# A change to a kernel

A Trainium2 kernel in Tile for eight cores. Each change is traced through the code before it is run; then its result is given, and at the end why.

## The inputs

From the reference program:

~~~python
kernel_name = 'mk_decoder_preln_d1_seqx_r4_a8357d'
~~~

The reference program's inputs, by name, type and shape, before any split over the cores:

~~~text
x: bfloat16 [32, 100, 256]
ctx_768: bfloat16 [32, 361, 192]
L0_attn_mu_x: bfloat16 [256]
L0_attn_W_x1: bfloat16 [160, 256]
L0_attn_W_x2: bfloat16 [256, 160]
L0_attn_x_bias: bfloat16 [5, 256]
L0_attn_W_r: bfloat16 [128, 256]
L0_attn_W_k: bfloat16 [128, 256]
L0_attn_W_v: bfloat16 [256, 256]
L0_attn_W_g: bfloat16 [256, 256]
L0_attn_A_w: bfloat16 [64, 256]
L0_attn_B_w: bfloat16 [128, 64]
L0_attn_b_w: bfloat16 [128]
L0_attn_bonus: bfloat16 [4, 32]
L0_attn_gn_weight: bfloat16 [256]
L0_attn_gn_bias: bfloat16 [256]
L0_attn_W_o: bfloat16 [256, 256]
L0_xattn_Wq: bfloat16 [256, 256]
L0_xattn_bq: bfloat16 [256]
L0_xattn_Wk: bfloat16 [192, 256]
L0_xattn_bk: bfloat16 [256]
L0_xattn_Wv: bfloat16 [192, 256]
L0_xattn_bv: bfloat16 [256]
L0_xattn_Wo: bfloat16 [256, 256]
L0_xattn_bo: bfloat16 [256]
L0_ffn_Wr: bfloat16 [8, 256]
L0_ffn_W1: bfloat16 [8, 1024, 256]
L0_ffn_W2: bfloat16 [8, 256, 512]
~~~

## The kernel

This version passes the check below. Parts that the changes do not touch are left out, as marked.

~~~python
import numpy as np
import ml_dtypes
import concourse.bass as bass
import concourse.tile as tile
from concourse import mybir
BF = mybir.dt.bfloat16
F32 = mybir.dt.float32
U16 = mybir.dt.uint16
ALU = mybir.AluOpType
ACT = mybir.ActivationFunctionType
AX = mybir.AxisListType
NB, T, D = 4, 100, 256
NT = NB * T
NKV = 361
KT = [(0, 128), (128, 128), (256, 105)]
LV = [128, 64, 32, 16, 8, 4]
def input_shard_spec():
    ax = ("core_a", "core_b", "hbm")
    return {"x": (ax, None, None), "ctx_768": (ax, None, None)}
def _decay_matrix():
    m = np.zeros((128, len(LV) * T), np.float32)
    for l, blk in enumerate(LV):
        c = blk // 2
        for t in range(T):
            mid = (t // blk) * blk + c
            if t >= mid:
                m[mid:t, l * T + t] = -1.0
            else:
                m[t + 1:min(mid, T), l * T + t] = -1.0
    return m.astype(ml_dtypes.bfloat16)
def _masks():
    s = (np.arange(128) % 32)[:, None]
    t = np.arange(32)[None, :]
    out = []
    for blk in (16, 8, 4):
        c = blk // 2
        out.append((s // blk == t // blk) & (s % blk < c) & (t % blk >= c))
    out.append((s // 2 == t // 2) & (s <= t))
    m = np.stack(out, 1)
    return m.reshape(128, 4 * 32)
# ... lines 41 to 71 left out
class VT:
    n = 0
    def __init__(self, pool, shape, dt, name, tag, bufs, psum):
        self.pool, self.shape, self.dt, self.name, self.tag, self.bufs, self.psum = pool, list(shape), dt, name, tag, bufs, psum
        self.F = int(np.prod(shape[1:]))
        self.idx = np.arange(shape[0] * self.F, dtype=np.int32).reshape(shape)
        self.acc, self.real, self.ops, self.live = [], None, [], False
        VT.n += 1
        self.order = VT.n
    def __getitem__(self, k):
        return FA(self, [], self.idx, self.dt)[k]
    def get(self):
        if self.real is None:
            self.real = self.pool.tile(self.shape, self.dt, name=self.name, tag=self.tag, bufs=self.bufs)
        return self.real
class FA:
    def __init__(self, vt, chain, idx, dt):
        self.vt, self.chain, self.idx, self.dt = vt, chain, idx, dt
    @property
    def shape(self):
        return self.idx.shape
    def _mk(self, c, idx, dt=None):
        return FA(self.vt, self.chain + [c], idx, dt or self.dt)
    def __getitem__(self, k):
        return self._mk(lambda a: a[k], self.idx[k])
    def rearrange(self, p, **kw):
        return self._mk(lambda a: a.rearrange(p, **kw), _rearr(self.idx, p, kw))
    def unsqueeze(self, d):
        return self._mk(lambda a: a.unsqueeze(d), np.expand_dims(self.idx, d))
    def broadcast_to(self, s):
        return self._mk(lambda a: a.broadcast_to(s), np.broadcast_to(self.idx, s))
    def bitcast(self, dt):
        return self._mk(lambda a: a.bitcast(dt), self.idx, dt)
    def get(self):
        a = self.vt.get()
        for c in self.chain:
            a = c(a)
        return a
    def region(self):
        v, F = self.idx, self.vt.F
        p0, p1 = int(v.flat[0]) // F, int(v[-1].flat[0]) // F
        m = np.zeros(F, bool)
        m[v[0].ravel() % F] = True
        return p0, p1, int.from_bytes(np.packbits(m).tobytes(), "big")
    def free(self):
        return int(np.prod(self.idx.shape[1:]))
class Pool_:
    def __init__(self, pool, bufs, psum=False):
        self.pool, self.bufs, self.psum = pool, bufs, psum
    def tile(self, shape, dt, name=None, tag=None, bufs=None):
        return VT(self.pool, shape, dt, name, tag or name, bufs or self.bufs, self.psum)
class Op:
    pass
class Rec:
    def __init__(self, tc, handles):
        self.dummy, self.fill0, self.slack, self.thr, self.extra, self.pace = None, 1000.0, 100.0, 3400.0, 2, 4200.0
        self.tc, self.ops, self.last, self.brk, self.bias, self.stage, self.handles = tc, [], None, False, 0, "", handles
    def eng(self, key, flex=False):
        return _Eng(self, key, self.handles[key], flex)
# ... lines 131 to 133 left out
        def fn(use):
            sc, bi = _g(scale), _g(bias)
            if use == "S":
                self.handles["S"].activation(out.get(), in_.get(), ACT.Identity, scale=sc, bias=bi)
            elif isinstance(scale, FA):
                self.handles["V"].tensor_scalar(out=out.get(), in0=in_.get(), scalar1=sc, scalar2=bi, op0=ALU.mult, op1=ALU.add)
            else:
                self.handles["V"].tensor_scalar(out=out.get(), in0=in_.get(), scalar1=bi, scalar2=None, op0=ALU.add)
        alts = {"V": 66.0 + n / (0.96 if in_.dt == F32 else 1.92) + 62.0 * v, "S": 51.0 + n / 1.2 + 93.0 * v}
        self.add("V", fn, [in_] + [q for q in (scale, bias) if isinstance(q, FA)], [out], alts["V"], 120.0, alts=alts)
    def copy(self, out, in_):
        n = out.free()
        def fn(use):
            if use == "S":
                self.handles["S"].copy(out=out.get(), in_=in_.get())
            else:
                self.handles["V"].tensor_copy(out=out.get(), in_=in_.get())
        self.add("V", fn, [in_], [out], 66.0 + n / 0.96, 110.0, alts={"V": 66.0 + n / (0.96 if in_.dt == F32 else 1.92), "S": 51.0 + n / 1.2})
    def collective(self, every, mine, cost=5000.0):
        def fn(use):
            ev, mg = every[:].get(), mine.get()
            with self.tc.collective(replica_groups=[list(range(8))], shared_outs=[ev], sems=1) as cc:
                (recv,) = cc.sems
                cc.remote_dma_broadcast_einops(ev, mg, remote_sem=recv, repeat="R p f -> S p R f")
                cc.wait_inc(recv, 16, acquire=[ev])
        self.add("G", fn, [mine], [every[:]], cost, 300.0)
# ... lines 160 to 186 left out
    def split(self):
        self.brk = True
    def run(self, seed=0):
        order = self.schedule(seed)
        self.emit(order)
# ... lines 192 to 215 left out
        def rate(t):
            k = tick(t)
            if cols.get(k - 1, 0) < self.thr:
                return 1.62
            return 1.0 if cols.get(k - 2, 0) >= self.thr else 0.82
        def count(s, c, w):
            for k in range(tick(s), tick(s + c) + 1):
                a, b = k * TK - PH, (k + 1) * TK - PH
                cols[k] = cols.get(k, 0) + w * max(0.0, min(b, s + c) - max(a, s)) / max(c, 1.0)
# ... lines 225 to 229 left out
        order = []
# ... lines 231 to 333 left out
    def restart(self):
        self.ops, self.last = [], None
    def in_order(self):
        with self.tc.nc.allow_low_precision(reason="bf16 operands of the next matmul"):
            for o in self.ops:
                for f in o.fns:
                    f(o.key)
    def emit(self, order):
        with self.tc.nc.allow_low_precision(reason="bf16 operands of the next matmul"), self.tc.manual_schedule():
            for o in order:
                for _ in range(o.fill):
                    d = self.dummy.get()
                    if o.ftile.dt == F32:
                        self.handles["PE"].matmul(o.ftile.get()[:, 0:256], d[:, 0:128], d[:, :].unsqueeze(1).broadcast_to([128, 2, 128]), start=True, stop=True)
                    else:
                        self.handles["PE"].transpose(o.ftile.get()[:, 0:128], d[:, 0:128], d[:, 0:128])
                for f in o.fns:
                    f(o.use)
    def slot_key(self, t):
        return t.tag
    def reserve(self, k):
        return 2 if k == "p1" else 0
def _g(a):
    return a.get() if isinstance(a, FA) else a
class _Eng:
    def __init__(self, rec, key, handle, flex=False):
        self.rec, self.key, self.h, self.flex = rec, key, handle, flex
    def __getattr__(self, name):
        def call(*args, **kw):
            return self.rec_op(name, args, kw)
        return call
    def rec_op(self, name, args, kw):
        pos = list(args)
        W, R = [], []
# ... lines 368 to 381 left out
        ps = any(a.vt.psum for a in W + R)
# ... lines 383 to 390 left out
        elif key == "PE":
# ... lines 392 to 395 left out
            cost = max(26.0, n * 0.52 + 2)
            if "tile_position" in kw:
                cost = n * 0.52 / kw.get("conc", 4)
                kw.pop("conc", None)
            lat = 250.0
            K = pos[1].shape[0]
            up = lambda v: 32 if v <= 32 else (64 if v <= 64 else 128)
            cfg = (up(K), up(pos[1].free()))
            w = n * K / 128 * (0.25 if "tile_position" in kw and W[0].shape[0] <= 32 else 1.0)
        elif key == "S":
            cost, lat = (51.0 if ps else 93.0) + n / 1.2 + 93.0 * sum(isinstance(kw.get(q), FA) for q in ("scale", "bias")), 130.0
            f = pos[2] if name == "activation" else None
            tab = "silu" if f == ACT.Silu else ("exp" if f in (ACT.Exp, ACT.Square) else None)
        elif key == "V":
            rate = 0.96
# ... lines 411 to 424 left out
        def fn(use):
            getattr(self.rec.handles[use], name)(*[_g(a) for a in pos], **{k: _g(a) for k, a in kw.items()})
        if self.flex:
            alts = {"V": cost, "G": 184.0 + n * 1.8}
        return self.rec.add(key, fn, R, W, cost, lat, dma=dma, tab=tab, alts=alts, w=w, cfg=cfg)
def kernel(tc, ins, outs):
    nc = tc.nc
    out = outs[0]
    rec = Rec(tc, {"V": nc.vector, "S": nc.scalar, "G": nc.gpsimd, "PE": nc.tensor, "SP": nc.sync})
    V, S, G, PE, SY = (rec.eng(k) for k in ("V", "S", "G", "PE", "SP"))
    cp = lambda out, in_: rec.copy(out, in_)
    VG = rec.eng("V", flex=True)
    XG = (V, VG)
    JB = 3000
    GB_ = 5000
    PB = 2
    GR = [(0, 2), (2, 2)]
    NL = len(LV) * T
    eye = np.eye(128, dtype=np.float32)
    hm = np.zeros((128, 2), np.float32)
    hm[:, 0] = ((np.arange(128) // 16) % 2 == 0) * 0.25
    hm[:, 1] = ((np.arange(128) // 16) % 2 == 1) * 0.25
    CC = 128 + 128 + 2 + NL + 16
    one_d = nc.inline_tensor(np.ones((1, NB * NKV), np.float32).astype(ml_dtypes.bfloat16), name="c_one")
    const_d = nc.inline_tensor(np.concatenate([eye, _masks().astype(np.float32), hm, _decay_matrix().astype(np.float32),
                                           np.eye(4, dtype=np.float32).reshape(1, 16).repeat(128, 0)], 1)
                               .astype(ml_dtypes.bfloat16), name="c_all")
    with tc.tile_pool(name="w", bufs=1) as wp_, tc.tile_pool(name="a", bufs=1) as aa_, \
            tc.tile_pool(name="r", bufs=2) as rp_, \
            tc.tile_pool(name="ps", bufs=8, space=bass.MemoryType.PSUM) as pp_:
        wp, ap_, rp, pp = Pool_(wp_, 1), Pool_(aa_, 1), Pool_(rp_, 2), Pool_(pp_, 8, True)
        def ps(dt=F32, name="pt"):
            return pp.tile([128, 512 if dt == F32 else 1024], dt, tag="p1", name=name)
        mul = lambda o, a, b: V.tensor_tensor(out=o, in0=a, in1=b, op=ALU.mult)
        dum = wp.tile([128, 128], BF, name="dum")
        V.memset(dum[:], 0.0)
        rec.dummy = dum
        mhalf = wp.tile([T, 8], F32, name="mhalf")
        V.memset(mhalf[:], -0.5)
        x_sb = wp.tile([T, NB, D], BF, name="x_sb")
        xv = ins["x"].rearrange("b t c -> t b c")
        cst = wp.tile([128, CC], BF, name="cst")
        vrow = wp.tile([32, 128], BF, name="vrow")
        V.memset(vrow[:], 0.0)
        wx2n = wp.tile([128, 2, 160], BF, name="wx2n")
        bwn = wp.tile([128, 64], BF, name="bwn")
        bwT = wp.tile([65, 128], BF, name="bwT")
        ctx_n = wp.tile([128, NB, 3, 192], BF, name="ctx_n")
        wk1 = wp.tile([96, D], BF, name="wk1")
        wk2 = wp.tile([97, D], BF, name="wk2")
        wv1 = wp.tile([96, D], BF, name="wv1")
        wv2 = wp.tile([97, D], BF, name="wv2")
        wq = wp.tile([128, 2, D], BF, name="wq")
        wo = wp.tile([128, 2, D], BF, name="wo")
        bo = wp.tile([T, D], BF, name="bo")
        wrn = wp.tile([8, D], BF, name="wrn")
# ... lines 481 to 483 left out
        decay = cst[:, 258:258 + NL]
        r2 = lambda k: ins[k].rearrange("(k p) -> k p", p=128)
        row = lambda k: ins[k].rearrange("(o c) -> o c", o=1)
        def tload(name, rows, cols, src=None):
            t = wp.tile([128, cols // 128, rows], BF, name="T" + name)
            SY.dma_start_transpose(out=t[:], in_=ins[name][:, :] if src is None else src)
            return t
        if True:
            SY.dma_start(out=x_sb[:], in_=xv)
            wx1T = tload("L0_attn_W_x1", 160, 256)
            wx2T = tload("L0_attn_W_x2", 256, 128, src=ins["L0_attn_W_x2"][:, 0:128])
            awT = tload("L0_attn_A_w", 64, 256)
            wrT = tload("L0_attn_W_r", 128, 256)
            wkT = tload("L0_attn_W_k", 128, 256)
            wvT = tload("L0_attn_W_v", 256, 256)
            wgT = tload("L0_attn_W_g", 256, 256)
            woT = tload("L0_attn_W_o", 256, 256)
            SY.dma_start(out=wq[:], in_=ins["L0_xattn_Wq"].rearrange("(k p) c -> p k c", p=128))
            SY.dma_start(out=wo[:], in_=ins["L0_xattn_Wo"].rearrange("(k p) c -> p k c", p=128))
            SY.dma_start(out=bo[:], in_=row("L0_xattn_bo").broadcast_to([T, D]))
            SY.dma_start(out=wrn[:], in_=ins["L0_ffn_Wr"][:, :])
            W1T, W2T = [], []
            for e in range(8):
                t1 = wp.tile([128, 2, 1024], BF, name="W1T%d" % e)
                SY.dma_start_transpose(out=t1[:], in_=ins["L0_ffn_W1"][e])
                W1T.append(t1)
                t2 = wp.tile([128, 4, 256], BF, name="W2T%d" % e)
                SY.dma_start_transpose(out=t2[:], in_=ins["L0_ffn_W2"][e])
                W2T.append(t2)
        S.dma_start(out=cst[:], in_=const_d[:, :])
        S.dma_start(out=wx2n[:], in_=ins["L0_attn_W_x2"].rearrange("(k p) c -> p k c", p=128))
        S.dma_start(out=bwn[:], in_=ins["L0_attn_B_w"][:, :])
        for i in range(2):
            S.dma_start(out=ctx_n[:, :, i, :], in_=ins["ctx_768"][:, i * 128:(i + 1) * 128, :].rearrange("b p c -> p b c"))
        xT = wp.tile([128, 2, NB, T + 1], BF, name="xT")
        V.memset(xT[:, :, :, 0:1], 0.0)
        KQ = wp.tile([128, NB, 2, 7, 128], BF, name="KQ")
        ind = wp.tile([128, 4, 32], BF, name="ind")
        V.tensor_copy(out=ind[:].rearrange("p c (a b) -> p c a b", b=4),
                      in_=cst[:, 858:874].rearrange("p (c b) -> p c b", b=4).unsqueeze(2).broadcast_to([128, 4, 8, 4]))
        SB = wp.tile([128, 4, 128], BF, name="SB")
        for c in range(4):
            G.tensor_copy(out=SB[:, c].rearrange("p (g r) -> p g r", r=32),
                          in_=cst[:, 0:128].rearrange("p (g r) -> p g r", r=32)[:, :, c:c + 1].broadcast_to([128, 4, 32]))
        ctxT1 = wp.tile([96, NB, NKV], BF, name="ctxT1")
        ctxT2 = wp.tile([97, NB, NKV], BF, name="ctxT2")
        SY.dma_start(out=ctxT2[96:97, :, :].rearrange("p b k -> p (b k)"), in_=one_d[:, :])
        wt = wp.tile([65, NT], BF, name="wt")
        SY.dma_start(out=wt[64:65, :], in_=one_d[:, 0:NT])
        mine = wp.tile([128, NB * D], BF, name="mine")
        def ln_stats(src, b0, nb):
            st = rp.tile([T, nb, 6], F32, name="st", bufs=PB)
            mv = rp.tile([T, nb, 2], F32, name="mv", bufs=PB)
            rs = rp.tile([T, nb], F32, name="rs", bufs=PB)
            for j in range(nb):
                V.bn_stats(out=st[:, j, :], in_=src[:, b0 + j, :])
                V.bn_aggr(out=mv[:, j, :], in_=st[:, j, :])
            V.tensor_scalar(out=rs[:], in0=mv[:, :, 1], scalar1=1e-5, scalar2=None, op0=ALU.add)
            G.tensor_tensor(out=rs[:], in0=rs[:], in1=mhalf[:, 0:nb], op=ALU.pow)
            return mv, rs
        def ln_T(src, b0, nb, dst, off, mv, rs):
            xn = rp.tile([T, nb, D], BF, name="xn", bufs=2)
            for j in range(nb):
                V.tensor_scalar(out=xn[:, j, :], in0=src[:, b0 + j, :], scalar1=mv[:, j, 0:1], scalar2=rs[:, j:j + 1],
                                op0=ALU.subtract, op1=ALU.mult)
            pt = ps(BF)
            for k in range(2):
                for j in range(nb):
                    c = (nb * k + j) * T
                    PE.transpose(pt[:, c:c + T], xn[:, j, k * 128:(k + 1) * 128], ident[0:T, 0:T])
            cp(out=dst[:, :, b0:b0 + nb, off:off + T], in_=pt[:, 0:2 * nb * T].rearrange("p (k b t) -> p k b t", k=2, b=nb))
        st1 = []
        if True:
            G.dma_start(out=vrow[0:2, :], in_=r2("L0_attn_mu_x"))
            G.dma_start(out=vrow[2:12, :], in_=ins["L0_attn_x_bias"].rearrange("n (k p) -> (n k) p", p=128))
            st1.append(ln_stats(x_sb, *GR[0]))
            G.dma_start(out=vrow[12:13, :], in_=ins["L0_attn_bonus"].rearrange("(o h) k -> o (h k)", o=1))
            G.dma_start(out=vrow[13:15, :], in_=r2("L0_attn_gn_weight"))
            G.dma_start(out=vrow[15:17, :], in_=r2("L0_attn_gn_bias"))
# ... lines 563 to 567 left out
            for w1_, w2_, n, bn in ((wk1, wk2, "L0_xattn_Wk", "L0_xattn_bk"), (wv1, wv2, "L0_xattn_Wv", "L0_xattn_bv")):
                G.dma_start(out=w1_[:], in_=ins[n][0:96, :])
                G.dma_start(out=w2_[0:96, :], in_=ins[n][96:192, :])
                G.dma_start(out=w2_[96:97, :], in_=row(bn))
            for b0, nb in GR:
                for q, l0, l1, c0, c1 in ((0, 0, 1, 64, T), (1, 0, 1, 0, 64), (0, 2, 3, 0, 96), (1, 2, 3, 0, 96), (1, 3, 7, T, 128)):
                    G.memset(KQ[:, b0:b0 + nb, q, l0:l1, c0:c1], 0.0)
            G.memset(mine[96:128, :], 0.0)
        ln_T(x_sb, *GR[0], xT, 1, *st1[0])
        vec = wp.tile([128, 32], F32, name="vec")
        hmask = wp.tile([128, 2], F32, name="hmask")
        gnh = wp.tile([128, 4], F32, name="gnh")
        wx2Tb = wp.tile([32, 256], BF, name="wx2Tb")
        wrt = wp.tile([128, 2, 8], BF, name="wrt")
# ... lines 582 to 590 left out
        V.tensor_copy(out=hmask[:], in_=cst[:, 256:258])
        V.tensor_scalar(out=gnh[:], in0=vec[:, 13:17], scalar1=0.5, scalar2=None, op0=ALU.mult)
        bqm = wp.tile([128, 2, 2], F32, name="bqm")
        V.tensor_tensor(out=bqm[:], in0=vec[:, 17:19].unsqueeze(2).broadcast_to([128, 2, 2]), in1=hmask[:].unsqueeze(1).broadcast_to([128, 2, 2]), op=ALU.mult)
        wmu = wp.tile([128, 2, 160], BF, name="wmu")
        wmm = wp.tile([128, 2, 160], BF, name="wmm")
        for k in range(2):
            V.tensor_scalar(out=wmu[:, k, :], in0=wx1T[:, k, :], scalar1=vec[:, k:k + 1], scalar2=None, op0=ALU.mult)
        V.tensor_tensor(out=wmm[:], in0=wx1T[:], in1=wmu[:], op=ALU.subtract)
        vs = wp.tile([128, 2, 4], F32, name="vs")
        wvc = wp.tile([128, 2, 256], BF, name="wvc")
        A = ap_.tile([T, 4, NB, T], BF, name="A")
        x1 = ap_.tile([T, NB, D], F32, name="x1")
        x1b = ap_.tile([T, NB, D], F32, name="x1b")
        h4 = lambda a: a.rearrange("p k (h v) -> p k h v", h=4)
        def phase1(b0, nb):
            W = nb * T
            rt = lambda shape, dt, name: rp.tile(shape, dt, name=name, bufs=PB)
            KS, QS = (KQ[:, b0:b0 + nb, q].rearrange("p b l t -> p l b t") for q in range(2))
            x0 = lambda k: xT[:, k, b0:b0 + nb, 1:T + 1]
            xs_ = lambda k: xT[:, k, b0:b0 + nb, 0:T]
            v4 = lambda a: a.rearrange("p k (b t) -> p k b t", b=nb)
            delta = rt([128, 2, W], BF, "delta")
            V.tensor_tensor(out=v4(delta[:]), in0=xT[:, :, b0:b0 + nb, 0:T], in1=xT[:, :, b0:b0 + nb, 1:T + 1], op=ALU.subtract)
            zp = ps()
            for j, (c0, cn) in enumerate(((0, 128), (128, 32))):
                n = 0
                for k in range(2):
                    for wmat, rhs in ((wmm, x0(k)), (wmu, xs_(k))):
                        PE.matmul(zp[0:cn, j * W:j * W + W], wmat[:, k, c0:c0 + cn], rhs, start=(n == 0), stop=(n == 3))
                        n += 1
            z0 = rt([128, W], BF, "z0")
            z1 = rt([32, W], BF, "z1")
            S.activation(z0[:], zp[:, 0:W], ACT.Tanh)
            S.activation(z1[:], zp[0:32, W:2 * W], ACT.Tanh)
            dm = {}
            def mixed(n):
                mp = ps()
                rec.split()
# ... lines 630 to 636 left out
                if n in (2, 3, 4):
                    for m in range(2):
                        rec.affine(t[:, m, :], mp[:, m * W:m * W + W], 1.0, vec[:, 2 + 2 * n + m:3 + 2 * n + m])
                    mul(t[:], t[:], delta[:])
                else:
                    for m in range(2):
                        V.scalar_tensor_tensor(out=t[:, m, :], in0=mp[:, m * W:m * W + W], scalar=vec[:, 2 + 2 * n + m:3 + 2 * n + m],
                                               in1=delta[:, m, :], op0=ALU.add, op1=ALU.mult)
                VG.tensor_tensor(out=v4(t[:]), in0=v4(t[:]), in1=xT[:, :, b0:b0 + nb, 1:T + 1], op=ALU.add)
                dm[n] = t
            def proj_T(outp, wT, n, c0, cn):
                for k in range(2):
                    PE.matmul(outp, wT[:, k, c0:c0 + cn], dm[n][:, k, :], start=(k == 0), stop=(k == 1))
# ... lines 650 to 653 left out
            mixed(2)
            S.activation(wt[0:64, b0 * T:b0 * T + W], wpp[0:64, 0:W], ACT.Tanh)
            lw = ps()
            for j in range(nb):
                PE.matmul(lw[0:T, j * 128:(j + 1) * 128], wt[:, (b0 + j) * T:(b0 + j + 1) * T], bwT[:, :], start=True, stop=True)
            w_sb = rt([T, nb, 128], BF, "w_sb")
            S.activation(w_sb[:].rearrange("p b k -> p (b k)"), lw[0:T, 0:nb * 128], ACT.Exp)
            rk = ps()
            rec.split()
            proj_T(rk[:, 0:W], wrT, 0, 0, 128)
            proj_T(rk[:, W:2 * W], wkT, 2, 0, 128)
            E = rt([128, 6, nb, T], BF, "E")
            for jl in range(2):
                for j in range(nb):
                    ep = ps()
                    rec.split()
                    PE.matmul(ep[:, 0:300], w_sb[:, j, :], decay[0:T, jl * 300:(jl + 1) * 300], start=True, stop=True)
                    S.activation(E[:, 3 * jl:3 * jl + 3, j, :], ep[:, 0:300].rearrange("p (l t) -> p l t", l=3), ACT.Exp)
            qk = rt([128, 2, nb, T], BF, "qk")
            cp(out=qk[:].rearrange("p a b t -> p (a b t)"), in_=rk[:, 0:2 * W])
            q_bf, k_bf = qk[:, 0], qk[:, 1]
            u = vec[:, 12:13]
            VG.tensor_scalar(out=QS[:, 6, :, 0:T:2], in0=q_bf[:, :, 0:T:2], scalar1=u, scalar2=None, op0=ALU.mult)
            VG.tensor_copy(out=QS[:, 6, :, 1:T:2], in_=q_bf[:, :, 1:T:2])
            VG.tensor_scalar(out=KS[:, 6, :, 1:T:2], in0=k_bf[:, :, 1:T:2], scalar1=u, scalar2=None, op0=ALU.mult)
            VG.tensor_copy(out=KS[:, 6, :, 0:T:2], in_=k_bf[:, :, 0:T:2])
            for l, lo, w in ((0, 64, 36), (1, 32, 32), (1, 96, 4)):
                mul(QS[:, l, :, lo:lo + w], q_bf[:, :, lo:lo + w], E[:, l, :, lo:lo + w])
            for l, lo, w in ((0, 0, 64), (1, 0, 32), (1, 64, 32)):
                mul(KS[:, l, :, lo:lo + w], k_bf[:, :, lo:lo + w], E[:, l, :, lo:lo + w])
            g32 = lambda a, o: a[:, :, 0:96].rearrange("p b (n s) -> p b n s", s=32)[:, :, :, o:o + 16]
            mul(g32(QS[:, 2], 16), g32(q_bf, 16), g32(E[:, 2], 16))
            mul(g32(KS[:, 2], 0), g32(k_bf, 0), g32(E[:, 2], 0))
            bc = lambda a: a.unsqueeze(1).broadcast_to([128, 3, nb, T])
            mul(QS[:, 3:6, :, 0:T], bc(q_bf), E[:, 3:6])
            mul(KS[:, 3:6, :, 0:T], bc(k_bf), E[:, 3:6])
            mixed(3)
            if b0 == 0:
                V.tensor_reduce(out=vs[:], in_=h4(wvT[:]), axis=AX.X, op=ALU.add)
                V.tensor_scalar(out=vs[:], in0=vs[:], scalar1=1.0 / 64, scalar2=None, op0=ALU.mult)
                V.tensor_tensor(out=h4(wvc[:]), in0=h4(wvT[:]), in1=vs[:].unsqueeze(3).broadcast_to([128, 2, 4, 64]), op=ALU.subtract)
            vp = ps()
            rec.split()
            for j in range(nb):
                for k in range(2):
                    PE.matmul(vp[0:T, j * 256:(j + 1) * 256], dm[3][:, k, j * T:(j + 1) * T], wvc[:, k, :], start=(k == 0), stop=(k == 1))
            v_sb = rt([T, nb, D], BF, "v_sb")
            cp(out=v_sb[:].rearrange("p b c -> p (b c)"), in_=vp[0:T, 0:nb * D])
            mixed(4)
            gp = ps()
            rec.split()
            for m in range(2):
                proj_T(gp[:, m * W:m * W + W], wgT, 4, m * 128, 128)
            sg = rt([128, 2 * W], BF, "sg")
            th = rt([128, 2 * W], BF, "th")
            S.activation(th[:], gp[:, 0:2 * W], ACT.Tanh, scale=0.5)
            V.scalar_tensor_tensor(out=sg[:], in0=th[:], scalar=1.0, in1=gp[:, 0:2 * W], op0=ALU.add, op1=ALU.mult)
            on = rt([T, nb, D], BF, "on")
            DC, DW = 2 * T, 32 * nb
            pts = [ps() for h in range(4)]
            hs = lambda h: slice(32 * h, 32 * h + 32)
            rec.split()
            for j in range(nb):
                for h in range(4):
                    PE.matmul(pts[h][0:T, j * T:(j + 1) * T], KS[hs(h), 0, j, 0:T], QS[hs(h), 0, j, 0:T],
                              start=(j == 0), stop=False, tile_position=(32 * h, 0), skip_group_check=True)
            for j in range(nb):
                for r, c, w in ((0, 32, 32), (64, 96, 4)):
                    for h in range(4):
                        PE.matmul(pts[h][r:r + 32, j * T + c:j * T + c + w], KS[hs(h), 1, j, r:r + 32], QS[hs(h), 1, j, c:c + w],
                                  start=False, stop=False, tile_position=(32 * h, r), skip_group_check=True)
                for i in range(3):
                    for h in range(4):
                        PE.matmul(pts[h][32 * i:32 * i + 32, j * T + 32 * i:j * T + 32 * i + 32], KS[hs(h), 2, j, 32 * i:32 * i + 32],
                                  QS[hs(h), 2, j, 32 * i:32 * i + 32],
                                  start=False, stop=True, tile_position=(32 * h, 32 * i), skip_group_check=True)
                for lv in range(4):
                    for i in range(4 if lv >= 2 else 3):
                        w = 32 if i < 3 else 4
                        for h in range(4):
                            c = DC + lv * DW + j * 32
                            PE.matmul(pts[h][32 * i:32 * i + w, c:c + 32], KS[hs(h), 3 + lv, j, 32 * i:32 * i + w],
                                      QS[hs(h), 3 + lv, j, 32 * i:32 * i + 32],
                                      start=False, stop=True, tile_position=(32 * h, 32 * i), skip_group_check=True)
            Dg = rt([128, 4, nb, 32], BF, "Dg")
            for h in range(4):
                cp(A[:, h, b0:b0 + nb, :], pts[h][0:T, 0:W].rearrange("p (b t) -> p b t", b=nb))
                for lv in (2, 3, 0, 1):
                    r = T if lv >= 2 else 96
                    src = pts[h][0:r, DC + lv * DW:DC + (lv + 1) * DW].rearrange("p (b t) -> p b t", b=nb)
                    mk = (maskb if lv == 2 else maski)[0:r, lv, :].unsqueeze(1).broadcast_to([r, nb, 32])
                    if lv == 2:
                        V.tensor_tensor(out=Dg[0:r, h], in0=src, in1=mk, op=ALU.mult)
                    else:
                        V.copy_predicated(out=Dg[0:r, h], mask=mk, data=src)
            for i in range(4):
                n = 32 if i < 3 else 4
                av = A[32 * i:32 * i + n, :, b0:b0 + nb, 32 * i:32 * i + n]
                V.tensor_tensor(out=av, in0=av, in1=Dg[32 * i:32 * i + n, :, :, 0:n], op=ALU.add)
            op_ = ps()
            for j in range(nb):
                for h in range(4):
                    PE.matmul(op_[0:T, j * 256 + 64 * h:j * 256 + 64 * h + 64], A[:, h, b0 + j, :], v_sb[:, j, 64 * h:64 * h + 64],
                              start=True, stop=True)
            sq = rp.tile([T, nb * 256], BF, name="sq", bufs=2)
            S.activation(sq[:], op_[0:T, 0:nb * 256], ACT.Square)
            var = rt([T, 4 * nb], F32, "var")
            V.tensor_reduce(out=var[:], in_=sq[:].rearrange("p (h v) -> p h v", v=64), axis=AX.X, op=ALU.add)
            V.tensor_scalar(out=var[:], in0=var[:], scalar1=1.0 / 64, scalar2=1e-5, op0=ALU.mult, op1=ALU.add)
            G.tensor_tensor(out=var[:], in0=var[:], in1=mhalf[:, 0:4 * nb], op=ALU.pow)
            V.tensor_tensor(out=on[:].rearrange("p b (h v) -> p (b h) v", h=4), in0=op_[0:T, 0:nb * 256].rearrange("p (h v) -> p h v", v=64),
                            in1=var[:].unsqueeze(2).broadcast_to([T, 4 * nb, 64]), op=ALU.mult)
            ot = ps(BF)
            for m in range(2):
# ... lines 768 to 771 left out
            for m in range(2):
                rec.affine(ao[:, m, :], ot[:, m * W:m * W + W], gnh[:, m:m + 1], gnh[:, 2 + m:3 + m])
            mul(ao[:].rearrange("p m w -> p (m w)"), ao[:].rearrange("p m w -> p (m w)"), sg[:])
            xp = ps()
            for j in range(nb):
                for m in range(2):
                    PE.matmul(xp[0:T, j * 256:(j + 1) * 256], ao[:, m, j * T:(j + 1) * T], woT[:, m, :], start=(m == 0), stop=(m == 1))
            V.tensor_tensor(out=x1[:, b0:b0 + nb, :].rearrange("p b c -> p (b c)"), in0=xp[0:T, 0:nb * 256],
                            in1=x_sb[:, b0:b0 + nb, :].rearrange("p b c -> p (b c)"), op=ALU.add)
            G.tensor_tensor(out=x1b[:, b0:b0 + nb, :], in0=x1[:, b0:b0 + nb, :], in1=bo[:].unsqueeze(1).broadcast_to([T, nb, D]), op=ALU.add)
        kT = ap_.tile([128, 2, NB, NKV], BF, name="kT")
        v2 = ap_.tile([128, NB, 3, D], BF, name="v2")
        def kvprep(b):
# ... lines 785 to 790 left out
            for m in range(2):
# ... lines 792 to 794 left out
                if m == 0:
                    cp(out=kT[:, m, b, :], in_=kp[:, 0:NKV])
                else:
                    cp(out=kT[:, m, b, :], in_=kp[:, 0:NKV])
            va, vb = ps(), ps()
            for i, (o, n) in enumerate(KT):
# ... lines 801 to 805 left out
        woj = wp.tile([128, 2, 2, D], BF, name="woj")
        def wo_prep():
            for m in range(2):
                for j in range(2):
                    VG.tensor_scalar(out=woj[:, m, j, :], in0=wo[:, m, :], scalar1=hmask[:, j:j + 1], scalar2=4.0, op0=ALU.mult, op1=ALU.mult)
            pr = ps(BF)
            for k in range(2):
                PE.transpose(pr[:, 8 * k:8 * k + 8], wrn[:, k * 128:(k + 1) * 128], ident[0:8, 0:8])
            cp(out=wrt[:].rearrange("p a b -> p (a b)"), in_=pr[:, 0:16])
        x2T = ap_.tile([128, 2, NB, T], BF, name="x2T")
        x2 = x1b
        Rall = wp.tile([128, NB, T], BF, name="Rall")
        Q2s = {}
        def phase2(b0, nb):
            W = nb * T
            mv, rs = ln_stats(x1, b0, nb)
            ln_T(x1, b0, nb, x2T, 0, mv, rs)
            Q2 = rp.tile([128, 2, 2, W], BF, name="Q2", bufs=len(GR))
            for j in range(nb):
                Q2s[b0 + j] = Q2[:, :, :, j * T:(j + 1) * T]
            qp = ps()
            for m in range(2):
                for k in range(2):
                    PE.matmul(qp[:, m * W:m * W + W], wq[:, k, m * 128:(m + 1) * 128], x2T[:, k, b0:b0 + nb, :],
                              start=(k == 0), stop=(k == 1))
                for j in range(2):
                    rec.affine(Q2[:, m, j, :], qp[:, m * W:m * W + W], hmask[:, j:j + 1], bqm[:, m, j:j + 1])
            steps = [(j, i) for j in range(nb) for i in range(3)]
            Ps, avs = {}, {}
            def scores(j, i):
                b = b0 + j
                o, n = KT[i]
                P = rp.tile([128, 4, 2, 200], BF, name="P", bufs=3)
                Ps[j, i] = P
                for g0 in (0, 2):
                    scs = {gi: ps() for gi in (g0, g0 + 1)}
                    rec.split()
                    for m in range(2):
                        for gi in (g0, g0 + 1):
                            PE.matmul(scs[gi][0:n, m * 200:(m + 1) * 200], kT[32 * gi:32 * gi + 32, m, b, o:o + n],
                                      Q2[32 * gi:32 * gi + 32, m, :, j * T:(j + 1) * T], start=True, stop=True, tile_position=(32 * gi, 0), conc=2)
                    for gi in (g0, g0 + 1):
                        S.activation(P[0:n, gi].rearrange("p m c -> p (m c)"), scs[gi][0:n, 0:400], ACT.Exp)
            def pv_(j, i):
                b = b0 + j
                o, n = KT[i]
                if i == 0:
                    avs[j] = (ps(), ps())
                av, sm = avs[j]
                rec.split()
                P = Ps.pop((j, i))
                for m in range(2):
                    for gi in range(4):
                        PE.matmul(av[32 * gi:32 * gi + 32, m * 200:(m + 1) * 200], v2[0:n, b, i, 128 * m + 32 * gi:128 * m + 32 * gi + 32],
                                  P[0:n, gi, m, :], start=(i == 0 and m == 0), stop=(i == 2), tile_position=(0, 32 * gi), skip_group_check=True)
                for q in range(4):
                    for gi in range(4):
                        PE.matmul(sm[32 * gi:32 * gi + 32, 0:T], ind[0:n, q, :], P[0:n, gi, q // 2, (q % 2) * T:(q % 2 + 1) * T],
                                  start=(i == 0 and q == 0), stop=(i == 2 and q == 3), tile_position=(0, 32 * gi), skip_group_check=True)
                if i == 2:
                    R = Rall[:, b, :]
                    V.reciprocal(out=R, in_=sm[:, 0:T])
                    rb = ps()
                    for c in range(4):
                        PE.matmul(rb[:, c * T:c * T + T], SB[:, c, :], R, start=True, stop=True)
                    avs_ = rp.tile([128, 400], BF, name="avs")
                    cp(avs_[:], av[:, 0:400])
                    TT = rp.tile([128, 2, 2, T], BF, name="TT")
                    mul(TT[:].rearrange("p m j t -> p (m j t)"), rb[:, 0:400], avs_[:])
                    yp = ps()
                    n_ = 0
                    for m in range(2):
                        for jj in range(2):
                            PE.matmul(yp[0:T, 0:256], TT[:, m, jj, :], woj[:, m, jj, :], start=(n_ == 0), stop=(n_ == 3))
                            n_ += 1
                    V.tensor_tensor(out=x2[:, b, :], in0=yp[0:T, 0:256], in1=x1b[:, b, :], op=ALU.add)
            base = rec.bias
            for n_, st_ in enumerate(steps):
                rec.bias = base + JB * st_[0]
                scores(*st_)
                if n_ > 0:
                    rec.bias = base + JB * steps[n_ - 1][0]
                    pv_(*steps[n_ - 1])
            pv_(*steps[-1])
        x3T = ap_.tile([128, 2, NB, T], BF, name="x3T")
        everys = [wp.tile([128, 8, 2 * D], BF, name="every0", tag="KQ"), ap_.tile([128, 8, D], BF, name="every1"), ap_.tile([128, 8, D], BF, name="every2")]
        ov = out.rearrange("(r b) t c -> t r b c", r=8)
        def phase3(b, via_tanh):
            st = rp.tile([T, 6], F32, name="st3")
            mv = rp.tile([T, 2], F32, name="mv3")
            rs = rp.tile([T, 1], F32, name="rs3")
            V.bn_stats(out=st[:], in_=x2[:, b, :])
            V.bn_aggr(out=mv[:], in_=st[:])
            V.tensor_scalar(out=rs[:], in0=mv[:, 1:2], scalar1=1e-5, scalar2=None, op0=ALU.add)
            G.tensor_tensor(out=rs[:], in0=rs[:], in1=mhalf[:, 0:1], op=ALU.pow)
            xn = rp.tile([T, D], BF, name="xn3")
            V.tensor_scalar(out=xn[:], in0=x2[:, b, :], scalar1=mv[:, 0:1], scalar2=rs[:, 0:1], op0=ALU.subtract, op1=ALU.mult)
            xf = rp.tile([T, D], F32, name="xf", bufs=1)
            VG.tensor_scalar(out=xf[:], in0=x2[:, b, :], scalar1=mv[:, 0:1], scalar2=rs[:, 0:1], op0=ALU.subtract, op1=ALU.mult)
            xl = rp.tile([T, D], BF, name="xl", bufs=1)
            VG.tensor_tensor(out=xl[:], in0=xf[:], in1=xn[:], op=ALU.subtract)
            pt = ps(BF)
            for k in range(2):
                PE.transpose(pt[:, k * T:k * T + T], xn[:, k * 128:(k + 1) * 128], ident[0:T, 0:T])
            cp(out=x3T[:, :, b, :], in_=pt[:, 0:2 * T].rearrange("p (k t) -> p k t", k=2))
            rec.split()
            pl = ps(BF)
            for k in range(2):
                PE.transpose(pl[:, k * T:k * T + T], xl[:, k * 128:(k + 1) * 128], ident[0:T, 0:T])
            x3l = rp.tile([128, 2, T], BF, name="x3l", bufs=1)
            cp(out=x3l[:], in_=pl[:, 0:2 * T].rearrange("p (k t) -> p k t", k=2))
            lp = ps()
            for k in range(4):
                PE.matmul(lp[0:T, 0:8], x3T[:, k, b, :] if k < 2 else x3l[:, k - 2, :], wrt[:, k % 2, :], start=(k == 0), stop=(k == 3))
            lg = rp.tile([T, 8], F32, name="lg")
            cp(out=lg[:], in_=lp[0:T, 0:8])
            mx = rp.tile([T, 8], F32, name="mx")
            V.max(out=mx[:], in_=lg[:])
            ms = rp.tile([T, 1], F32, name="ms")
            V.tensor_scalar(out=ms[:], in0=mx[:, 0:1], scalar1=mx[:, 1:2], scalar2=-0.5, op0=ALU.add, op1=ALU.mult)
            ex = rp.tile([T, 8], F32, name="ex")
            S.activation(ex[:], lg[:], ACT.Tanh, bias=ms[:, 0:1])
            ge = rp.tile([T, 8], F32, name="ge")
            V.tensor_scalar(out=ge[:], in0=lg[:], scalar1=mx[:, 1:2], scalar2=0.25 if via_tanh else 0.5, op0=ALU.is_ge, op1=ALU.mult)
            gt = rp.tile([T, 8], BF, name="gt")
            V.scalar_tensor_tensor(out=gt[:], in0=ex[:], scalar=1.0, in1=ge[:], op0=ALU.add, op1=ALU.mult)
            GB = rp.tile([128, 8, T], BF, name="GB", bufs=2)
            for e2 in range(2):
                gb = ps()
                for j in range(4):
                    PE.matmul(gb[:, j * T:j * T + T], gt[:, 4 * e2 + j:4 * e2 + j + 1].broadcast_to([T, 128]), ident[0:T, 0:T], start=True, stop=True)
                cp(out=GB[:, 4 * e2:4 * e2 + 4, :].rearrange("p e t -> p (e t)"), in_=gb[:, 0:400])
            xgs = [rp.tile([128, 2, T], BF, name="xg", bufs=6) for e in range(8)]
            for e in range(8):
                XG[e % 2].tensor_tensor(out=xgs[e][:], in0=x3T[:, :, b, :], in1=GB[:, e, :].unsqueeze(1).broadcast_to([128, 2, T]), op=ALU.mult)
            acc = ps(name="acc")
            for e in range(8):
                at = rp.tile([128, 4, T], BF, name="at", bufs=3)
# ... lines 944 to 952 left out
                if via_tanh:
                    si = rp.tile([128, 400], F32, name="si", bufs=3)
                    S.activation(si[:], hg[:, 0:400], ACT.Tanh, scale=0.5)
                    V.scalar_tensor_tensor(out=si[:], in0=si[:], scalar=1.0, in1=hg[:, 0:400], op0=ALU.add, op1=ALU.mult)
                else:
                    si = rp.tile([128, 400], BF, name="sj", tag="si", bufs=3)
                    S.activation(si[:], hg[:, 0:400], ACT.Silu)
                V.tensor_tensor(out=at[:].rearrange("p f t -> p (f t)"), in0=hv[:, 0:400], in1=si[:], op=ALU.mult)
                for m in range(2):
                    for f in range(4):
                        PE.matmul(acc[:, m * T:m * T + T], W2T[e][:, f, m * 128:(m + 1) * 128], at[:, f, :],
                                  start=(e == 0 and f == 0 and m == 0), stop=(e == 7 and f == 3), skip_group_check=True)
            yT = rp.tile([128, 2, T], BF, name="yT")
# ... lines 966 to 968 left out
            for m in range(2):
                PE.transpose(yt[0:T, m * 128:m * 128 + 128], yT[:, m, :], ident)
            V.tensor_tensor(out=mine[0:T, b * D:(b + 1) * D], in0=yt[0:T, 0:256], in1=x2[:, b, :], op=ALU.add)
            if b == 0:
                return
# ... lines 974 to 981 left out
        fl = wp.tile([128, 8], BF, name="fl")
        efl = wp.tile([128, 8, 8], BF, name="efl")
        one1 = wp.tile([128, 1], BF, name="one1")
        G.memset(one1[:], 1.0)
        bad = wp.tile([1, 1], mybir.dt.int32, name="bad")
        def check():
            okr = rp.tile([128, 1], F32, name="okr")
            okt = rp.tile([128, NT], BF, name="okt", tag="E", bufs=PB)
            rf = Rall[:].rearrange("p b t -> p (b t)")
            V.tensor_scalar(out=okt[:], in0=rf, scalar1=1e-30, scalar2=None, op0=ALU.is_ge)
            V.scalar_tensor_tensor(out=okt[:], in0=rf, scalar=1e20, in1=okt[:], op0=ALU.is_le, op1=ALU.mult)
            V.tensor_reduce(out=okr[:], in_=okt[:], axis=AX.X, op=ALU.min)
            V.tensor_copy(out=fl[:], in_=okr[:].broadcast_to([128, 8]))
            rec.collective(efl, fl[:], 4000.0)
            fs = ps()
            PE.matmul(fs[0:1, 0:64], one1[:], efl[:].rearrange("p r f -> p (r f)"), start=True, stop=True)
            fm = rp.tile([1, 1], F32, name="fm")
            V.tensor_reduce(out=fm[:], in_=fs[0:1, 0:64], axis=AX.X, op=ALU.min)
            V.tensor_scalar(out=bad[:], in0=fm[:], scalar1=127.5, scalar2=None, op0=ALU.is_lt)
        def safe_attention(b):
            G.tensor_tensor(out=x2[:, b, :], in0=x1[:, b, :], in1=bo[:], op=ALU.add)
            y = rp.tile([T, D], BF, name="ys", tag="on", bufs=PB)
            for h in range(16):
                m, gi, par = h // 8, (h % 8) // 2, h % 2
                sc = ps()
                PE.matmul(sc[0:T, 0:NKV], Q2s[b][32 * gi:32 * gi + 32, m, par, :], kT[32 * gi:32 * gi + 32, m, b, :],
                          start=True, stop=True, tile_position=(32 * gi, 0))
                s1 = rp.tile([T, NKV], F32, name="s1", tag="E", bufs=PB)
                V.tensor_scalar(out=s1[:], in0=sc[0:T, 0:NKV], scalar1=10000.0, scalar2=-10000.0, op0=ALU.min, op1=ALU.max)
                nm = rp.tile([T, 2], F32, name="nm", tag="lg")
                V.tensor_reduce(out=nm[:, 0:1], in_=s1[:], axis=AX.X, op=ALU.max)
                V.tensor_scalar(out=nm[:, 0:1], in0=nm[:, 0:1], scalar1=-1.0, scalar2=None, op0=ALU.mult)
                p = rp.tile([T, NKV], BF, name="pn", tag="P", bufs=3)
                S.activation(p[:], s1[:], ACT.Exp, bias=nm[:, 0:1])
                V.tensor_reduce(out=nm[:, 1:2], in_=p[:], axis=AX.X, op=ALU.add)
                V.reciprocal(out=nm[:, 1:2], in_=nm[:, 1:2])
# ... lines 1018 to 1020 left out
                pT = rp.tile([128, 3, T], BF, name="pT", tag="P", bufs=3)
# ... lines 1022 to 1024 left out
                for i, (o, n) in enumerate(KT):
                    PE.matmul(op[0:T, 0:16], pT[0:n, i, :], v2[0:n, b, i, 16 * h:16 * h + 16], start=(i == 0), stop=(i == 2))
                V.tensor_scalar(out=y[:, 16 * h:16 * h + 16], in0=op[0:T, 0:16], scalar1=nm[:, 1:2], scalar2=None, op0=ALU.mult)
            tp = ps(BF)
            for m in range(2):
                PE.transpose(tp[:, m * T:m * T + T], y[:, m * 128:(m + 1) * 128], ident[0:T, 0:T])
            yT = rp.tile([128, 2, T], BF, name="yTs", tag="ao", bufs=PB)
            V.tensor_copy(out=yT[:].rearrange("p m t -> p (m t)"), in_=tp[:, 0:2 * T])
            xp = ps()
            for m in range(2):
                PE.matmul(xp[0:T, 0:D], yT[:, m, :], wo[:, m, :], start=(m == 0), stop=(m == 1))
            V.tensor_tensor(out=x2[:, b, :], in0=xp[0:T, 0:D], in1=x2[:, b, :], op=ALU.add)
        def stage(name, bias, *fs):
            rec.stage, rec.bias = name, bias
            rec.split()
            for f, a in fs:
                f(*a)
        kvs = [(kvprep, (0,)), (kvprep, (1,)), (wo_prep, ()), (kvprep, (2,)), (kvprep, (3,))]
        for n, gr in enumerate(GR):
            if n == 0:
                stage("P1_0", 0, (phase1, gr))
                stage("kva", 4000, *kvs[:3])
            else:
                stage("P1_%d" % n, GB_ * n, (ln_T, (x_sb, *gr, xT, 1, *st1[n])), (phase1, gr))
        stage("kvb", GB_, *kvs[3:])
        for n, gr in enumerate(GR):
            stage("P2_%d" % n, GB_ * n, (phase2, gr))
        stage("ck", 20000, (check, ()))
        for b in range(4):
            stage("M%d" % b, 4000 * b, (phase3, (b, b < 2)))
        rec.run(76)
        redo = nc.values_load(bad[0:1, 0:1].get(), min_val=0, max_val=1)
        with tc.If(redo > 0, preferred_fallthrough_block=False):
            rec.restart()
            for b in range(4):
                safe_attention(b)
                phase3(b, False)
            rec.in_order()
~~~

## The check

Each version is built for the chip and then run in the instruction-level simulator with its race detector on. The run must end, and the outputs must be finite and agree with the reference within bounds. A version can fail by a data race, a semaphore race, a deadlock, NaN or inf, wrong values, a read of memory that it has not written, or a refusal by the build. The simulator fills memory that was never written with NaN and refuses most reads of bytes that still belong to an earlier tile. Tile gives a tile its slot at its first write; tiles of one tag take their slots in the order in which the code first writes them, while other ready work may be reordered; a deadlock over slots is found when the kernel is built. The race detector takes semaphore waits and drains, with what follows from them, as order. Queue order serves between TensorE's matmuls and transposes, except in the row-tile case below; on another engine it does not order a compute instruction's write after an earlier compute instruction's read, whatever the distance. It also counts as data races, when nothing orders them, two engines on one PSUM bank and 32-partition quadrant, reads included; two matmuls from different row tiles of one tiling mode into one bank and quadrant; and two Pool instructions in which different Q7 cores both read or both write the same 16 partitions, the cores being counted from each operand's start partition. A wait on an engine's compute instruction covers its earlier compute instructions. Most reads of SBUF or PSUM bytes last written under another tensor's name are refused, padding included.

## Change 1, to the kernel above

~~~diff
--- before.py
+++ after.py
@@ -455,7 +455,7 @@
         wp, ap_, rp, pp = Pool_(wp_, 1), Pool_(aa_, 1), Pool_(rp_, 2), Pool_(pp_, 8, True)
         def ps(dt=F32, name="pt"):
             return pp.tile([128, 512 if dt == F32 else 1024], dt, tag="p1", name=name)
-        mul = lambda o, a, b: V.tensor_tensor(out=o, in0=a, in1=b, op=ALU.mult)
+        mul = lambda o, a, b: VG.tensor_tensor(out=o, in0=a, in1=b, op=ALU.mult)
         dum = wp.tile([128, 128], BF, name="dum")
         V.memset(dum[:], 0.0)
         rec.dummy = dum
@@ -544,7 +544,7 @@
         def ln_T(src, b0, nb, dst, off, mv, rs):
             xn = rp.tile([T, nb, D], BF, name="xn", bufs=2)
             for j in range(nb):
-                V.tensor_scalar(out=xn[:, j, :], in0=src[:, b0 + j, :], scalar1=mv[:, j, 0:1], scalar2=rs[:, j:j + 1],
+                VG.tensor_scalar(out=xn[:, j, :], in0=src[:, b0 + j, :], scalar1=mv[:, j, 0:1], scalar2=rs[:, j:j + 1],
                                 op0=ALU.subtract, op1=ALU.mult)
             pt = ps(BF)
             for k in range(2):
@@ -611,7 +611,7 @@
             xs_ = lambda k: xT[:, k, b0:b0 + nb, 0:T]
             v4 = lambda a: a.rearrange("p k (b t) -> p k b t", b=nb)
             delta = rt([128, 2, W], BF, "delta")
-            V.tensor_tensor(out=v4(delta[:]), in0=xT[:, :, b0:b0 + nb, 0:T], in1=xT[:, :, b0:b0 + nb, 1:T + 1], op=ALU.subtract)
+            VG.tensor_tensor(out=v4(delta[:]), in0=xT[:, :, b0:b0 + nb, 0:T], in1=xT[:, :, b0:b0 + nb, 1:T + 1], op=ALU.subtract)
             zp = ps()
             for j, (c0, cn) in enumerate(((0, 128), (128, 32))):
                 n = 0
@@ -691,7 +691,7 @@
             if b0 == 0:
                 V.tensor_reduce(out=vs[:], in_=h4(wvT[:]), axis=AX.X, op=ALU.add)
                 V.tensor_scalar(out=vs[:], in0=vs[:], scalar1=1.0 / 64, scalar2=None, op0=ALU.mult)
-                V.tensor_tensor(out=h4(wvc[:]), in0=h4(wvT[:]), in1=vs[:].unsqueeze(3).broadcast_to([128, 2, 4, 64]), op=ALU.subtract)
+                VG.tensor_tensor(out=h4(wvc[:]), in0=h4(wvT[:]), in1=vs[:].unsqueeze(3).broadcast_to([128, 2, 4, 64]), op=ALU.subtract)
             vp = ps()
             rec.split()
             for j in range(nb):
@@ -837,15 +837,14 @@
                 o, n = KT[i]
                 P = rp.tile([128, 4, 2, 200], BF, name="P", bufs=3)
                 Ps[j, i] = P
-                for g0 in (0, 2):
-                    scs = {gi: ps() for gi in (g0, g0 + 1)}
+                for m in range(2):
+                    scs = [ps(), ps()]
                     rec.split()
-                    for m in range(2):
-                        for gi in (g0, g0 + 1):
-                            PE.matmul(scs[gi][0:n, m * 200:(m + 1) * 200], kT[32 * gi:32 * gi + 32, m, b, o:o + n],
-                                      Q2[32 * gi:32 * gi + 32, m, :, j * T:(j + 1) * T], start=True, stop=True, tile_position=(32 * gi, 0), conc=2)
-                    for gi in (g0, g0 + 1):
-                        S.activation(P[0:n, gi].rearrange("p m c -> p (m c)"), scs[gi][0:n, 0:400], ACT.Exp)
+                    for gi in range(4):
+                        PE.matmul(scs[gi // 2][0:n, (gi % 2) * 200:(gi % 2 + 1) * 200], kT[32 * gi:32 * gi + 32, m, b, o:o + n],
+                                  Q2[32 * gi:32 * gi + 32, m, :, j * T:(j + 1) * T], start=True, stop=True, tile_position=(32 * gi, 0), conc=4)
+                    for g2 in range(2):
+                        S.activation(P[0:n, 2 * g2:2 * g2 + 2, m, :], scs[g2][0:n, 0:400].rearrange("p (g c) -> p g c", g=2), ACT.Exp)
             def pv_(j, i):
                 b = b0 + j
                 o, n = KT[i]
@@ -871,7 +870,7 @@
                     avs_ = rp.tile([128, 400], BF, name="avs")
                     cp(avs_[:], av[:, 0:400])
                     TT = rp.tile([128, 2, 2, T], BF, name="TT")
-                    mul(TT[:].rearrange("p m j t -> p (m j t)"), rb[:, 0:400], avs_[:])
+                    V.tensor_tensor(out=TT[:].rearrange("p m j t -> p (m j t)"), in0=rb[:, 0:400], in1=avs_[:], op=ALU.mult)
                     yp = ps()
                     n_ = 0
                     for m in range(2):
@@ -899,7 +898,7 @@
             V.tensor_scalar(out=rs[:], in0=mv[:, 1:2], scalar1=1e-5, scalar2=None, op0=ALU.add)
             G.tensor_tensor(out=rs[:], in0=rs[:], in1=mhalf[:, 0:1], op=ALU.pow)
             xn = rp.tile([T, D], BF, name="xn3")
-            V.tensor_scalar(out=xn[:], in0=x2[:, b, :], scalar1=mv[:, 0:1], scalar2=rs[:, 0:1], op0=ALU.subtract, op1=ALU.mult)
+            VG.tensor_scalar(out=xn[:], in0=x2[:, b, :], scalar1=mv[:, 0:1], scalar2=rs[:, 0:1], op0=ALU.subtract, op1=ALU.mult)
             xf = rp.tile([T, D], F32, name="xf", bufs=1)
             VG.tensor_scalar(out=xf[:], in0=x2[:, b, :], scalar1=mv[:, 0:1], scalar2=rs[:, 0:1], op0=ALU.subtract, op1=ALU.mult)
             xl = rp.tile([T, D], BF, name="xl", bufs=1)
@@ -1052,7 +1051,7 @@
         stage("ck", 20000, (check, ()))
         for b in range(4):
             stage("M%d" % b, 4000 * b, (phase3, (b, b < 2)))
-        rec.run(76)
+        rec.run(36)
         redo = nc.values_load(bad[0:1, 0:1].get(), min_val=0, max_val=1)
         with tc.If(redo > 0, preferred_fallthrough_block=False):
             rec.restart()
~~~

### Trace

1. The diff, hunk by hunk.
- `mul` goes from `V` to `VG`: the flexible handle, which may place the op on Vector or Pool. It touches every `mul` operand.
- `ln_T`: the `xn` write goes to `VG`; operands `src`, `mv`, `rs`, tag `xn`.
- `phase1`: `delta` goes to `VG`; reads `xT`.
- `phase1`: `wvc` goes to `VG`; reads `wvT` and `vs`.
- `scores`: the loop over `g0` becomes a loop over `m`; `scs` becomes a list of two banks of tag `p1`; four matmuls per pass; two `Exp` activations into `P` with another slice.
- `pv_`: the `TT` product is written out on `V`, with `rb` in PSUM.
- `phase3`: `xn3` goes to `VG`.
- `rec.run(76)` becomes `rec.run(36)`: another seed for the schedule.

2. `mul` on the flexible handle: does any remaining `mul` have an operand in PSUM, which Pool cannot reach? The printed callers are `mul(t[:], t[:], delta[:])`, the `QS`/`KS` products from `q_bf`, `k_bf` and `E`, the `g32` pair, the two `bc` products, and `ao` with `sg`. `qk`, `E`, `KQ`, `delta` and `sg` come from `rt` or `wp`, so they are in SBUF, and `ao` is used as a tile of the same kind. The one call with a PSUM input, `rb[:, 0:400]`, is exactly the one rewritten as `V.tensor_tensor(out=TT[:]...)`. Vector takes one PSUM input there (`rb`) and one from SBUF (`avs_`), which is allowed. Nothing illegal remains in that hunk.

3. Do the `VG` forms race on Pool between Q7 cores? The operands of `mul`, `delta`, `wvc` and `xn` all start at partition 0: `QS[:, l, ...]`, `xn[:, j, :]` on T = 100 partitions, `xf` on the same. Core k then handles partitions 16k to 16k+15 in every one of them, so no two cores meet on one group. Cross-engine order is Tile's to generate from the accesses. The memsets of `KQ` on `G` precede the `QS`/`KS` writes in the code and touch the tensor under its own name. Among these operands, that closes the question.

4. `xn` and `xn3` on Pool: inputs are `x_sb` (bf16), `x1` or `x2` (F32), all SBUF, with per-partition scalars from `mv` and `rs`. The passing `xf` line already issues the same subtract and multiply with `VG` on the same scalar kinds, so the form is known to the recorder. For `wvc`, the subtraction mixes bf16 `wvT` with F32 `vs` broadcast over 64; all of it is in SBUF, shapes [128, 2, 4, 64] on each side. Legal by the same reading.

5. `scores`, shapes. Trip m = 0: `scs = [ps(), ps()]`, banks called X and Y. For gi = 0 the output is `scs[0][0:n, 0:200]`, for gi = 1 `scs[0][0:n, 200:400]`, for gi = 2 `scs[1][0:n, 0:200]`, for gi = 3 `scs[1][0:n, 200:400]`. Each moving operand is `Q2[32*gi:32*gi+32, m, :, j*T:(j+1)*T]`, [32, 2, 100], 200 columns. Trip m = 1 takes two fresh tiles and repeats. Each bank holds 400 of 512 columns, so a matmul stays inside one bank.

6. Does the activation cover `P` as before? `P[0:n, 2*g2:2*g2+2, m, :]` has shape [n, 2, 200]; the input `scs[g2][0:n, 0:400]` rearranged with g = 2 is [n, 2, 200]. Group gi = 2*g2+g lands in `P[0:n, gi, m, :]`. Over m = 0, 1 and g2 = 0, 1 the four writes fill all of `P[0:n]`, which `pv_` reads as `P[0:n, gi, m, :]` and `P[0:n, gi, q // 2, ...]`. Nothing unwritten is read, and the values mean the same.

7. Does `start=True` on gi = 1 harm gi = 0? The Trainium skill's PSUM page states that such a matmul clears status bits and not data over the bank and the written quadrants. Each output is a single, complete matmul with K = 32, so nothing accumulates afterwards onto columns 0 to 199. No wrong sum arises from the bits.

8. Row tiles. The matmuls carry `tile_position=(32 * gi, 0)`, so gi = 0 is row tile 0 and gi = 1 is row tile 32, in one tiling mode (K = 32, `n` columns of weights). Both write partitions 0 to n-1 of bank X. For i = 0, n = 128, so all four quadrants are shared; for i = 2, n = 105, which still reaches partition 104 and thus all four. The pair gi = 2 and gi = 3 does the same in bank Y with row tiles 64 and 96.

9. What orders gi = 0 before gi = 1? Both are on TensorE. No wait stands between them in the printed loop; no data passes from one to the other, and their columns are disjoint. The Trainium skill's PSUM page says that different row tiles may not access one bank at the same time and that software must synchronise them, and that such writes into one bank and quadrant raise a collision. Tile gives two TensorE instructions queue order only, which does not suffice across row tiles. Separate columns do not help, since the conflict goes by bank and quadrant.

10. How did the earlier code stand? `scs = {gi: ps() for gi in (g0, g0 + 1)}` gave each gi its own bank; both m of one gi, the same row tile, shared it. In `phase1`, `pts[h]` likewise takes only row tile `32 * h`. The new grouping removes that separation. Could the scheduler, whose body is left out, place something between gi = 0 and gi = 1 that orders them? Another TensorE instruction adds no completion wait by itself, and across 4 batches, 3 key blocks, 2 values of m and 2 banks there are 48 such pairs, each next to its partner in code order. An accidental wait for every pair is not in any printed line.

11. Slots: the old loop took two `p1` tiles per `g0`, the new one two per `m`, four per call either way, in 8 slots. `rec.split()` stays after the allocation. `rec.run(36)` only changes the seed of the schedule; `schedule` is left out, so whether seed 36 can jam is not settled here, but no printed line adds pressure on the tag. SBUF tiles are unchanged in size.

12. Weighing. The engine moves, the `TT` rewrite and the shapes hold up under the printed lines. The `scores` loop puts two row tiles of one mode into one bank and its quadrants with nothing to order them, on any schedule. The race detector counts that as a data race, and the build has no printed check that meets it earlier. The forecast is a data race at the score matmuls of gi = 0 and gi = 1.

Verdict before the run: it fails with a data race (chance of passing: 4 in 100).

### Result

The version failed with a data race.

~~~text
concourse.bass_interp.WorkerRaceCondition: Worker process crashed during simulation: 1 (exit code 1), 2 (exit code 1), 3 (exit code 1), 4 (exit code 1), 5 (exit code 1), 6 (exit code 1), 7 (exit code 1), 8 (exit code 1)
Worker 1 raised bass_rust.PsumBankConflict: PSUM bank conflict (core 0): PE WRITE(pt_1171) and the earlier PE WRITE(pt_1171) both use PSUM bank 1, partitions 0-31, and nothing orders them: the earlier instruction is PE instruction #1216 and engine PE is only synchronized with PE instructions through #1194. PSUM collision: two Tensor Engine matmuls from different row tiles (stationary operands at SBUF partitions 0 and 32, tiling mode 32x128) write the same PSUM bank quadrant (partitions 0-127 and 0-127) without ordering. The PE array runs different row tiles of one tiling mode concurrently; on  [cut]
Prior Instruction I-1182 :  PE Matmult wait:S[DVE_88]>=135 out=[dt.float32@pt_1171_set:[[512, 128], [1, 200]]] in=[dt.bfloat16@Q2_1164_set:[[800, 32], [200, 2], [1, 100]], dt.bfloat16@kT_808_set:[[2888, 32], [1, 128]]] start_tensor_calc=True stop_tensor_calc=True tile_size=(32, 128) tile_position=(0, 0) ldweights=False  layer=timed_kernel
Current Instruction I-1183 :  PE Matmult out=[dt.float32@pt_1171_set+200:[[512, 128], [1, 200]]] in=[dt.bfloat16@Q2_1164_set+25600:[[800, 32], [200, 2], [1, 100]], dt.bfloat16@kT_808_set+92416:[[2888, 32], [1, 128]]] start_tensor_calc=True stop_tensor_calc=True tile_size=(32, 128) tile_position=(32, 0) ldweights=False  update:S[PE_88]+=12 layer=timed_kernel
Prior Instruction Traceback:
File "kernel.py", line 1054, in kernel
rec.run(36)
File "kernel.py", line 191, in run
self.emit(order)
File "kernel.py", line 351, in emit
f(o.use)
File "kernel.py", line 426, i
~~~

## Trying a fix

Steps 8 and 9 found this: I-1182 and I-1183, row tiles 0 and 32, both write `pt_1171`, bank 1. The repair chosen is one row tile per bank; restoring `g0` grouping supplies it with two `p1` tiles per pass. Other printed row-tiled sites comply; other hunks stay.

~~~diff
--- before.py
+++ after.py
@@ -838,12 +838,13 @@
                 P = rp.tile([128, 4, 2, 200], BF, name="P", bufs=3)
                 Ps[j, i] = P
-                for m in range(2):
-                    scs = [ps(), ps()]
+                for g0 in (0, 2):
+                    scs = {gi: ps() for gi in (g0, g0 + 1)}
                     rec.split()
-                    for gi in range(4):
-                        PE.matmul(scs[gi // 2][0:n, (gi % 2) * 200:(gi % 2 + 1) * 200], kT[32 * gi:32 * gi + 32, m, b, o:o + n],
-                                  Q2[32 * gi:32 * gi + 32, m, :, j * T:(j + 1) * T], start=True, stop=True, tile_position=(32 * gi, 0), conc=4)
-                    for g2 in range(2):
-                        S.activation(P[0:n, 2 * g2:2 * g2 + 2, m, :], scs[g2][0:n, 0:400].rearrange("p (g c) -> p g c", g=2), ACT.Exp)
+                    for m in range(2):
+                        for gi in (g0, g0 + 1):
+                            PE.matmul(scs[gi][0:n, m * 200:(m + 1) * 200], kT[32 * gi:32 * gi + 32, m, b, o:o + n],
+                                      Q2[32 * gi:32 * gi + 32, m, :, j * T:(j + 1) * T], start=True, stop=True, tile_position=(32 * gi, 0), conc=2)
+                    for gi in (g0, g0 + 1):
+                        S.activation(P[0:n, gi].rearrange("p m c -> p (m c)"), scs[gi][0:n, 0:400], ACT.Exp)
             def pv_(j, i):
                 b = b0 + j
~~~

Each score bank now receives both values of `m` from a single row tile, so the reported pair writes different banks. The tile count per pass stays two, four per call. The remaining risk is a fault in the schedule of the patched version: a flexible op that Pool cannot run, or a slot jam with seed 36 in the left-out scheduler. The printed operands are all in SBUF and start at partition 0, so a pass is likely. Chance of passing: 86 in 100.

The patched version passed the check.

The run confirms that one row tile per bank clears the race, with seed 36 and the moves to `VG` in place; the patched version was not run on a chip. The patch cures the fault. It gives up the whole `scores` hunk: four row tiles per pass with `conc=4`, and the activations that span two gi. The passing run therefore tested the other hunks together, without this one; none was run singly. By the rule, four banks in each pass over `m`, one for each gi, would also keep the row tiles apart.

## Why change 1 failed

The rule stands in the message and in the Trainium skill's PSUM page: matmuls from different row tiles of one tiling mode must not write one bank and quadrant unordered, whatever their columns. Before the change, `scs = {gi: ps() for gi in (g0, g0 + 1)}` protected these lines; the writes for m = 0 and 1 that shared a bank came from one row tile.

The fault is real on a chip too: the page reports this case measured, with error 1004 at four or more fp32 columns per matmul, and these have 200. This kernel on a chip: not run.

The trace in hindsight. Steps 8 and 9 decided it, and both hold. Step 10 named rightly what protected the earlier code, a bank per gi, and its count of 48 pairs holds.

Step 10's doubt about an ordering placed by the left-out `schedule` is settled for the reported pair: none was there. Step 11 left seed 36 open. The failing version was built and reached simulation, so no deadlock over slots was found in it, and the patched version passed with the same seed.

To carry over. When matmuls with different row `tile_position` values are regrouped, check that no two row tiles of one tiling mode write the same PSUM bank and quadrant with nothing to order them. A bank for each row tile ensures it; separate columns of one bank do not.
